# A change to a kernel

A Trainium2 kernel in raw Bass. Each change is traced through the code before it is run; then its result is given, and at the end why.

## The inputs

From the reference program:

~~~python
kernel_name = 'mk_xattn_seq_d2_seqx_r4_15ef7e'
~~~

The reference program's inputs, by name, type and shape:

~~~text
x: float32 [2, 512, 512]
ctx_2048: float32 [2, 1024, 512]
mask_Bx1xSxS2_ff0: float32 [2, 1, 512, 1024]
L0_xattn_Wq: float32 [512, 512]
L0_xattn_bq: float32 [512]
L0_xattn_Wk: float32 [512, 128]
L0_xattn_bk: float32 [128]
L0_xattn_Wv: float32 [512, 128]
L0_xattn_bv: float32 [128]
L0_xattn_Wo: float32 [512, 512]
L0_xattn_bo: float32 [512]
L0_xattn_gamma: float32 [512]
L0_xattn_beta: float32 [512]
L1_xattn_ln1_scale: float32 [512]
L1_xattn_ln1_offset: float32 [512]
L1_xattn_wq1: float32 [512, 2048]
L1_xattn_bq1: float32 [2048]
L1_xattn_wk1: float32 [512, 2048]
L1_xattn_bk1: float32 [2048]
L1_xattn_wv1: float32 [512, 2048]
L1_xattn_bv1: float32 [2048]
L1_xattn_wo1: float32 [2048, 512]
L1_xattn_bo1: float32 [512]
L1_xattn_bias_k1: float32 [1, 1, 16, 128]
L1_xattn_bias_v1: float32 [1, 1, 16, 128]
L1_xattn_ln2_scale: float32 [512]
L1_xattn_ln2_offset: float32 [512]
L1_xattn_wq2: float32 [512, 2048]
L1_xattn_bq2: float32 [2048]
L1_xattn_wk2: float32 [512, 2048]
L1_xattn_bk2: float32 [2048]
L1_xattn_wv2: float32 [512, 2048]
L1_xattn_bv2: float32 [2048]
L1_xattn_wo2: float32 [2048, 512]
L1_xattn_bo2: float32 [512]
L1_xattn_bias_k2: float32 [1, 1, 16, 128]
L1_xattn_bias_v2: float32 [1, 1, 16, 128]
L1_xattn_ln_mlp_scale: float32 [512]
L1_xattn_ln_mlp_offset: float32 [512]
L1_xattn_w_fc1: float32 [512, 2048]
L1_xattn_b_fc1: float32 [2048]
L1_xattn_w_fc2: float32 [2048, 512]
L1_xattn_b_fc2: float32 [512]
~~~

## The kernel

This version passes the check below. Parts that the changes do not touch are left out, as marked.

~~~python
from contextlib import ExitStack
import numpy as np
import concourse.bass as bass
from concourse import mybir
F32 = mybir.dt.float32
F32R = mybir.dt.float32r
BF16 = mybir.dt.bfloat16
F16 = mybir.dt.float16
ALU = mybir.AluOpType
ACT = mybir.ActivationFunctionType
AX = mybir.AxisListType
P = 128
B, L, S, D = 2, 512, 1024, 512
CT, LT, ST = D // P, L // P, S // P
KVH, GROUPS, HD = 8, 4, 16
NH0 = KVH * GROUPS
LAYERS, HEADS, KD = 2, 16, 128
PAIRS = HEADS // 2
F = 2048
FPAIRS = F // 256
# ... lines 21 to 28 left out
UNITS0 = KVP * LT
STEPS0 = UNITS0 * UNIT
RING = 2 * GROUPS
STEPS = 2 * LT
P_V, P_Q = (2, 3, 5, 6), (4, 7, 8, 9)
# ... lines 34 to 47 stand in the diff
F_Q0, F_K0, F_Q1, F_K1 = 0, (1, 2), 3, (4, 5)
FS_K0, FS_K1, FS_Q0, FS_Q1 = (0, 1), (2, 3), 4, 5
F_PAIR, V_PAIR = 6, 4
X_LAYER = HEADS - 2
QK_B = 1 + LAYERS * PAIRS + FPAIRS // 2
V_B = LAYERS * PAIRS
VO_B = 2 * LAYERS * PAIRS + FPAIRS
ROWS = 2 + LAYERS
TURNS = 1 + LAYERS
TURN_ORDER = (2, 3, 0, 1)
PASSES = ((0, 0), (0, 1), (1, 0))
def build(nc, d):
    with ExitStack() as ctx:
# ... lines 61 to 74 left out
        hT = sb("hT", [P, CT, L], F32R, 2)
# ... lines 76 to 127 left out
        wa = sb("wa", [P, 3, CT, 256], F32R, 2)
# ... lines 129 to 159 left out
        ps_s = [ctx.enter_context(nc.psum_tensor(f"ps_s{i}", [P, S], F32)) for i in range(2)]
        ps_t = [ctx.enter_context(nc.psum_tensor(f"ps_t{i}", [P, 512], F32)) for i in range(2)]
        ps_m = [ctx.enter_context(nc.psum_tensor(f"ps_m{i}", [P, 512], F32)) for i in range(2)]
# ... lines 163 to 169 left out
        qk_in, vo_in, bv_in = sem("qk_in"), sem("vo_in"), sem("bv_in")
# ... lines 171 to 178 left out
        vo_hi, vo_lo = sem("vo_hi"), sem("vo_lo")
        bank_filled = sem("bank_filled")
        bank_free = sem("bank_free")
        m_filled, m_free = sem("m_filled"), sem("m_free")
# ... lines 183 to 191 left out
        turn_filled, h_done, h_hi, h_lo = sem("turn_filled"), sem("h_done"), sem("h_hi"), sem("h_lo")
# ... lines 193 to 213 left out
        def k_half(h, i):
            return [x[:, i * 512:(i + 1) * 512] for x in kT[h]]
# ... lines 216 to 219 left out
        def bank1(n):
            return ring1[n % RING1]
# ... lines 222 to 364 left out
        def _(pool):
# ... lines 366 to 374 left out
            pool.sem_inc(vo_lo, 1)
# ... lines 376 to 379 left out
            def lo_qk(use, slot):
                pool.wait_ge(qk_hi, 2 * use + slot + 1)
                flat = [w[:, slot].rearrange("p c n -> p (c n)") for w in wa]
                lo(flat[1], stg_qk[:, slot, :], flat[0]).then_inc(qk_lo, 1)
            def lo_v(use):
                pool.wait_ge(vo_hi, use + 1)
                flat = wa[1][:, 2].rearrange("p c n -> p (c n)"), wa[0][:, 2].rearrange("p c n -> p (c n)")
                lo(flat[0], stg_vo[:].rearrange("p s n -> p (s n)"), flat[1]).then_inc(vo_lo, 1)
            def lo_o(use, w=wo):
                pool.wait_ge(vo_hi, use + 1)
                lo(w[1][:], stg_vo[:], w[0][:]).then_inc(vo_lo, 1)
# ... lines 391 to 395 left out
                nc.gpsimd.tensor_tensor(x_res[:], x_res[:], of[:].unsqueeze(1).to_broadcast([P, LT, D]),
                                        ALU.add).then_inc(row_added, 1)
            def lo_turn(k):
                for i in range(2):
# ... lines 400 to 405 stand in the diff
                for c in range(CT - 1):
                    pool.wait_ge(in_hi, b * (CT + 2) + 1 + c + 1)
                    lo(ctxT[1][:, c, :], st_ctx[:, c, :], ctxT[0][:, c, :]).then_inc(ctx_lo, 1)
                lo_w0(b * QK_B, w0q)
# ... lines 410 to 412 left out
                def value_rows(f):
                    y, pr = divmod(f, PAIRS)
                    w, at_bias = wob[f % 2], (4 * y + 3) * HEADS + 2 * pr
                    pool.wait_ge(wob_in[f % 2], 16 * (b * PAIRS + f // 2 + 1))
                    nc.gpsimd.tensor_tensor(w[:], w[:], cols[:, at_bias:at_bias + 2].unsqueeze(2)
                                            .to_broadcast([P, 2, D]), ALU.mult).then_inc(wob_scaled, 1)
                    pool.wait_ge(wob_scaled, b * V_B + f + 1)
                    for s in range(2):
                        nc.gpsimd.tensor_tensor(acc[:, y, :], acc[:, y, :], w[:, s, :], ALU.add).then_inc(acc_done, 1)
                        pool.wait_ge(acc_done, (b * V_B + f) * 2 + s + 1)
# ... lines 423 to 426 left out
                for y in range(LAYERS):
                    def lo_proj(k):
                        pool.wait_ge(proj_hi, V0 + k + 1)
                        dst = v_tiles(k)
                        lo(dst[1], proj[k % 2][:].rearrange("p (s n) -> p s n", s=2), dst[0]).then_inc(proj_lo, 1)
# ... lines 432 to 435 left out
                    def denominators(it, h):
                        hs = slice(h * LT, (h + 1) * LT)
                        pool.wait_ge(px_done, 2 * it + h + 1)
                        nc.gpsimd.tensor_tensor(z[:, hs], sums[:, hs], pext[:, hs], ALU.add).then_inc(z_done, 1)
                    f0 = y * PAIRS
                    x0, h0 = (b * LAYERS + y) * X_LAYER, (b * LAYERS + y) * HEADS
                    V0 = (b * V_B + f0) * V_PAIR
                    if y == 0:
                        lo_qk(b * QK_B + 1, 0)
# ... lines 445 to 455 stand in the diff
                        if not first:
# ... lines 457 to 474 stand in the diff
                        lo_moved(x + 1, (0, 1))
                        V0 = (b * V_B + f + 1) * V_PAIR
                        lo_proj(0)
                        lo_moved(x + 1, (2,))
                        lo_proj(1)
                    body(0, True)
# ... lines 481 to 487 stand in the diff
                lo_turn(b * TURNS + 2)
                pool.wait_ge(ln_done, (b * 3 + 3) * LT)
                pool.wait_ge(row_in, 16 * (2 * b + 2))
                add_row()
                lo_o(b * VO_B + 2 * V_B, w2[0])
# ... lines 493 to 500 left out
        def _(act):
# ... lines 502 to 506 left out
            def split_qk(use, slot):
                act.wait_ge(qk_in, 16 * (use + 1))
                copy(wa[0][:, slot].rearrange("p c n -> p (c n)"), stg_qk[:, slot, :]).then_inc(qk_hi, 1)
# ... lines 510 to 519 left out
            def turn_hi(k):
                for i, c in enumerate(TURN_ORDER):
                    act.wait_ge(h_done, CT * k + i + 1)
                    copy(hT[0][:, c, :], h_fea[:, c, :]).then_inc(h_hi, 1)
            with act.Fori(0, B) as b:
# ... lines 525 to 530 left out
                copy(hT[0][:], st_x[:]).then_inc(in_hi, 1)
# ... lines 532 to 538 left out
                def wide(i, n, col, scale):
                    act.wait_ge(bank_filled, nb + n + 1)
# ... lines 541 to 575 left out
                for t in range(STEPS0):
# ... lines 577 to 581 left out
                    if t % UNIT == GROUPS - 1 and t > UNIT:
                        u = t // UNIT - 1
                        act.wait_ge(rb0_filled, b * UNITS0 + u + 1)
                        copy(rb0[u % 2][:], ps_m[u % 2][:, P:2 * P]).then_inc(rb0_done, 1)
                act.wait_ge(rb0_filled, b * UNITS0 + UNITS0)
                copy(rb0[1][:], ps_m[1][:, P:2 * P]).then_inc(rb0_done, 1)
# ... lines 588 to 591 left out
                for y in range(LAYERS):
                    def hi_proj(n, k):
                        act.wait_ge(m_free, rt + n + RING1 + 1)
                        copy(v_tiles(k)[0], proj[k % 2][:].rearrange("p (s n) -> p s n", s=2)).then_inc(proj_hi, 1)
                    def hi_column(n, kind, h, dst):
                        act.wait_ge(m_filled, rt + n + 1)
                        act.sem_inc(apart_act, 1)
                        nc.scalar.activation(dst[0], bank1(n)[:], ACT.Identity, scale=1.0,
                                             bias=cols[:, bass.ds(at_cols + kind * HEADS + h, 1)]).then_inc(col_hi, 1)
                    def exp(t):
                        i = t % STEPS
                        act.wait_ge(nm_done, T + t + 1)
                        nc.scalar.activation(p[t % 2][:], ps_s[t % 2][:], ACT.Exp, bias=nm[:, i:i + 1],
                                             scale=SCALE1, accum_out=sums[:, i:i + 1]).then_inc(exp_done, 1)
                    def exp_moved(t, x):
                        act.wait_ge(pb_done, LT * x + t % LT + 1)
                        exp(t)
                    def turned(n, t):
                        for q in range(2):
                            act.wait_ge(m_filled, rt + n + q + 1)
                            copy(turned_in(pT[0], q, t % LT), turned_from(bank1(n + q))).then_inc(t_hi, 1)
# ... lines 613 to 616 left out
                    def extra_weights(h):
                        hs = slice(h * LT, (h + 1) * LT)
                        nc.scalar.activation(pext[:, hs], nm[:, hs], ACT.Exp).then_inc(px_done, 1)
                    def hi_c(n):
                        act.wait_ge(proj_lo, V0 + V_PAIR + 2)
                        act.wait_ge(m_filled, rt + n + 1)
                        copy(cT[0][:], bank1(n)[:]).then_inc(c_hi, 1)
                    f0 = y * PAIRS
                    x0, h0 = (b * LAYERS + y) * X_LAYER, (b * LAYERS + y) * HEADS
                    T = (b * V_B + f0) * STEPS
# ... lines 627 to 633 stand in the diff
                        split_v(b * VO_B)
                        root(b * ROWS)
                        for i in range(2):
                            hi_column(M_K0[i], 1, 0, k_half(0, i))
# ... lines 638 to 656 stand in the diff
                        it = b * V_B + f
                        T, V0 = it * STEPS, it * V_PAIR
                        rt = b * M_B + pr * M_PAIR
                        n = M_LOOP[y]
# ... lines 661 to 677 stand in the diff
                        hi_column(n + K0[1], 1, 0, k_half(0, 1))
                        hi_moved(x, (1, 2, 3))
                        exp_moved(8, x + 1)
                        hi_column(n + Q1, 0, 1, q_all(1))
                        exp_moved(9, x + 1)
# ... lines 683 to 697 left out
                    it = b * V_B + f
                    T, V0, rt = it * STEPS, it * V_PAIR, b * M_B
                    n = M_TAIL[y]
                    more = y + 1 < LAYERS
# ... lines 702 to 730 stand in the diff
                def gelu(fp):
                    act.wait_ge(g_lo, (b * FPAIRS + fp) * 2 + 2)
                    for i in range(2):
                        act.wait_ge(bank_filled, b * U_B + U_B - U_MLP + 2 * fp + i + 1)
# ... lines 735 to 752 left out
        def _(pe):
            def passes(out, lhs, rhs, n_tiles, start=True, stop=True):
                for c in range(n_tiles):
                    for i, (x, y) in enumerate(PASSES):
# ... lines 757 to 774 stand in the diff
            def turn(k, src, ready=None):
                for lt in range(LT):
                    if ready is not None:
                        pe.wait_ge(ln_done, ready + lt + 1)
                    for c in TURN_ORDER:
                        mm = nc.tensor.transpose(turned_bank(c)[:, lt * P:(lt + 1) * P],
                                                 src[:, lt, c * P:(c + 1) * P], ident[:])
                        if lt == LT - 1:
                            mm.then_inc(turn_filled, 1)
# ... lines 784 to 787 left out
            with pe.Fori(0, B) as b:
# ... lines 789 to 800 left out
                for c in range(CT):
# ... lines 802 to 805 left out
                    for i in range(2):
                        mm = add_k(i, c, 0, 1, stop=c == CT - 1)
                        if c == CT - 1:
                            mm.then_inc(bank_filled, 1)
                def project_q0(i):
                    free(nb + P_Q[i])
                    passes(ps_m[P_Q[i] % 2][:], lambda x, c: w0q[x][:, c, i * P:(i + 1) * P],
                           lambda y, c: hT[y][:, c, :], CT).then_inc(bank_filled, 1)
                def project_v0(i):
                    free(nb + P_V[i])
                    for s in range(2):
                        st = 2 * i + s
                        mm = passes(ps_m[P_V[i] % 2][:, s * 256:(s + 1) * 256],
                                    lambda x, c: ctxT[x][:, c, st * P:(st + 1) * P],
                                    lambda y, c: w0kv[y][:, c, :], CT)
                    mm.then_inc(bank_filled, 1)
# ... lines 822 to 824 left out
                pe.wait_ge(qk_lo, 2 * (b * QK_B) + 4)
# ... lines 826 to 904 left out
                for y in range(LAYERS):
                    def free1(n):
                        pe.wait_ge(m_free, rt + n + 1)
                    def freed(n):
                        pe.wait_ge(m_free, rt + n + RING1 + 1)
                    def project(n, slot, h, src, tokens):
                        free1(n)
                        passes(bank1(n)[:], lambda x, c: wa[x][:, slot, c, h * P:(h + 1) * P],
                               lambda q, c: src[q][:, c, tokens], CT).then_inc(m_filled, 1)
                    def project_k(n, h, i):
                        project(n, 1, h, ctxT, slice(i * 512, (i + 1) * 512))
                    def project_q(n, h):
                        project(n, 0, h, hT, slice(0, L))
                    def project_v(n, i):
                        free1(n)
                        for s in range(2):
                            st = 2 * i + s
                            mm = passes(bank1(n)[:, s * 256:(s + 1) * 256],
                                        lambda x, c: ctxT[x][:, c, st * P:(st + 1) * P],
                                        lambda q, c: wa[q][:, 2, c, :], CT)
                        mm.then_inc(m_filled, 1)
                    def scores(t):
                        h, lt = t // LT % 2, t % LT
                        if t >= 2:
                            pe.wait_ge(exp_done, T + t - 1)
                        for n in range(2):
                            mm = passes(ps_s[t % 2][:, n * 512:(n + 1) * 512],
                                        lambda x, c: qT[h][x][:, lt * P:(lt + 1) * P],
                                        lambda q, c: kT[h][q][:, n * 512:(n + 1) * 512], 1)
                        mm.then_inc(s_filled, 1)
                    def turned(n, t):
                        pe.wait_ge(exp_done, T + t + 1)
                        for q in range(2):
                            free1(n + q)
                            for s in range(4):
                                st = 4 * q + s
                                mm = nc.tensor.transpose(bank1(n + q)[:, s * P:(s + 1) * P],
                                                         p[t % 2][:, st * P:(st + 1) * P], ident[:])
                            mm.then_inc(m_filled, 1)
                    def values(n, h, x=None):
                        free1(n)
                        out = bank1(n)[:].rearrange("p (t j n) -> p t j n", t=LT, j=4)
                        for st in range(ST):
                            if st % 2 == 0:
                                if h == 0:
                                    pe.wait_ge(proj_lo, V0 + st // 2 + 3)
                                if x is not None and st == 0:
                                    pe.wait_ge(moved_lo, 4 * x + 8)
                            for i, (a, c) in enumerate(PASSES):
                                mm = nc.tensor.matmul(out, v[a][:, st, h * P:(h + 1) * P],
# ... lines 955 to 957 left out
                        mm.then_inc(m_filled, 1)
                    def output(ns, h, of, lts):
                        freed(of)
                        for n, lt in zip(ns, lts):
                            free1(n)
                            passes(bank1(n)[:], lambda x, c: cT[x][:, lt * P:(lt + 1) * P],
                                   lambda q, c: wo[q][:, h, :], 1).then_inc(m_filled, 1)
                    f0 = y * PAIRS
# ... lines 966 to 973 stand in the diff
                        for i in range(2):
                            project_k(M_K0[i], 0, i)
                        pe.wait_ge(bank_free, nb + U_PROJ0 + LT + 2)
                        for i in range(2):
                            project_k(M_K1[i], 1, i)
                        pe.wait_ge(vo_lo, b * VO_B + 2)
# ... lines 980 to 1014 stand in the diff
                        project_k(n + K0[0], 0, 0)
                        project_k(n + K0[1], 0, 1)
                        pe.wait_ge(vo_lo, b * VO_B + 2 * f + 3)
                        output([n + o for o in OUT0], 0, n + PV0, range(LT))
# ... lines 1019 to 1028 left out
                        pe.wait_ge(vo_lo, b * VO_B + 2 * f + 4)
# ... lines 1030 to 1035 left out
                    it = b * V_B + f
                    T, V0, rt = it * STEPS, it * V_PAIR, b * M_B
                    n = M_TAIL[y]
                    more = y + 1 < LAYERS
                    out0, out1 = ([n + o for o in (L_OUT0 if more else E_OUT0)],
                                  [n + o for o in (L_OUT1 if more else E_OUT1)])
                    freed(n - M_PAIR + K1[1])
                    scores(4)
# ... lines 1044 to 1074 stand in the diff
                def hidden(fp):
                    slot = fp % 2
# ... lines 1077 to 1086 stand in the diff
                        pe.wait_ge(g_lo, (b * FPAIRS + fp) * 2 + i + 3)
                        for lt in range(LT):
                            mm = passes(ps_s[lt // 2][:, (lt % 2) * 512:(lt % 2 + 1) * 512],
                                        lambda x, c: gT[fp % 2][i][x][:, lt * P:(lt + 1) * P],
                                        lambda q, c: w2[fp % 2][q][:, i, :], 1,
                                        start=fp == 0 and i == 0, stop=fp == FPAIRS - 1 and i == 1)
                    mm.then_inc(mlp_out, 1)
# ... lines 1094 to 1099 left out
        def _(dve):
# ... lines 1101 to 1120 left out
            def summed(add, free, n):
                for lt in range(LT + 1):
                    if lt < LT:
                        add(lt)
                    if lt > 0:
                        dve.wait_ge(free, n + lt)
                        apart()
                        mm = nc.vector.bn_stats(stats[:, lt - 1, :], x_res[:, lt - 1, :])
                link(mm)
                apart()
            def norm(k, eps, between):
                for lt in range(LT):
                    mm = nc.vector.bn_aggr(mean_var[:, lt, :], stats[:, lt, :])
# ... lines 1134 to 1160 left out
            with dve.Fori(0, B) as b:
# ... lines 1162 to 1246 left out
                for y in range(LAYERS):
                    def column(kind, h):
                        return cols[:, bass.ds(at_cols + kind * HEADS + h, 1)]
                    def lo_column(n, k, kind, h, dst):
                        dve.wait_ge(col_hi, F0 + k + 1)
                        nc.vector.scalar_tensor_tensor(out=dst[1], in0=bank1(n)[:], scalar=column(kind, h),
                                                       in1=f32(dst[0]), op0=ALU.add, op1=sub).then_inc(m_free, 1)
                    def add_bv(n, k):
                        dve.wait_ge(m_filled, rt + n + 1)
                        dve.wait_ge(proj_lo, V0 + k + 1)
                        nc.vector.tensor_tensor(proj[k % 2][:].rearrange("p (s n) -> p s n", s=2),
                                                bank1(n)[:].rearrange("p (s n) -> p s n", s=2),
                                                bv_row[:].unsqueeze(1).to_broadcast([P, 2, 256]), ALU.add)\
                            .then_inc(m_free, 1)
                    def maxima(t):
                        i = t % STEPS
                        dve.wait_ge(s_filled, T + t + 1)
                        nc.vector.tensor_reduce(nmx[:, i:i + 1], ps_s[t % 2][:], AX.X, ALU.max, negate=True)\
                            .then_inc(raw_done, 1)
                        dve.wait_ge(raw_done, T + t + 1)
                        nc.vector.tensor_scalar(nm[:, i:i + 1], nmx[:, i:i + 1], 0.0, SCALE1,
                                                ALU.min, ALU.mult).then_inc(nm_done, 1)
                    def turned(n, t, k):
                        for q in range(2):
                            dve.wait_ge(t_hi, h0 + k + 2 * (t % LT) + q + 1)
                            nc.vector.tensor_tensor(turned_in(pT[1], q, t % LT), turned_from(bank1(n + q)),
                                                    f32(turned_in(pT[0], q, t % LT)), sub).then_inc(m_free, 1)
                    def blocks(t, x):
# ... lines 1275 to 1278 left out
                        dve.wait_ge(exp_done, T + t + 1)
# ... lines 1280 to 1282 left out
                    def lo_c(n, g):
                        dve.wait_ge(c_hi, h0 + g + 1)
                        nc.vector.tensor_tensor(cT[1][:], bank1(n)[:], f32(cT[0][:]), sub).then_inc(m_free, 1)
                    def denominators(h):
                        hs = slice(h * LT, (h + 1) * LT)
                        dve.wait_ge(z_done, 2 * it + h + 1)
                        nc.vector.reciprocal(r[:, hs], z[:, hs]).then_inc(den_done, 1)
                    def output(ns, h, lts):
                        dve.wait_ge(den_done, 2 * it + h + 1)
                        for n, lt in zip(ns, lts):
                            dve.wait_ge(m_filled, rt + n + 1)
                            t = h * LT + lt
                            nc.vector.scalar_tensor_tensor(
                                out=x_res[:, lt, :], in0=bank1(n)[:], scalar=r[:, t:t + 1],
                                in1=x_res[:, lt, :], op0=ALU.mult, op1=ALU.add).then_inc(m_free, 1)
                    f0 = y * PAIRS
                    it = b * V_B + f0
# ... lines 1300 to 1306 stand in the diff
                                lo_column(M_K0[i], FS_K0[i], 1, 0, k_half(0, i))
                        norm(b * ROWS, EPS0, k0)
                        dve.wait_ge(rows0_in, 16 * (b + 1))
                        apart()
                        for i, (col, op) in enumerate(((mean_var[:, :, 0], sub), (lnv[:, 4, :], ALU.mult))):
                            for lt in range(LT):
                                mm = nc.vector.scalar_tensor_tensor(
# ... lines 1314 to 1316 left out
                            if i == 0:
                                for j in range(2):
                                    lo_column(M_K1[j], FS_K1[j], 1, 1, k_half(1, j))
                        apart()
                        for lt in range(LT):
                            mm = nc.vector.bn_stats(stats[:, lt, :], x_res[:, lt, :])
# ... lines 1323 to 1365 stand in the diff
                        output([n + o for o in OUT0], 0, range(LT))
                        maxima(8)
                        lo_column(n + Q1, F_Q1, 0, 1, q_all(1))
                        maxima(9)
# ... lines 1370 to 1377 left out
                        blocks(11, x + 1)
                        lo_column(n + K1[1], F_K1[1], 1, 1, k_half(1, 1))
                        output([n + o for o in OUT1], 1, range(LT))
                        V0 = (it + 1) * V_PAIR
# ... lines 1382 to 1390 stand in the diff
                    more = y + 1 < LAYERS
                    out0, out1 = ([n + o for o in (L_OUT0 if more else E_OUT0)],
                                  [n + o for o in (L_OUT1 if more else E_OUT1)])
                    at_cols = (y + 1) * 4 * HEADS
                    maxima(4)
# ... lines 1396 to 1420 stand in the diff
                features(b * TURNS + 2, LAYERS * 2 * CT)
                for fp in range(FPAIRS):
                    for i in range(2):
                        dve.wait_ge(g_hi, (b * FPAIRS + fp) * 2 + i + 1)
# ... lines 1425 to 1482 left out
~~~

## The check

Each version is built for the chip and then run in the instruction-level simulator with its race detector on. The run must end, and the outputs must be finite and agree with the reference within bounds. A version can fail by a data race, a semaphore race, a deadlock, NaN or inf, wrong values, a read of memory that it has not written, or a refusal by the build. The simulator fills memory that was never written with NaN and refuses most reads of bytes that still belong to an earlier tile.

## Change 1, to the kernel above

~~~diff
--- before.py
+++ after.py
@@ -34,14 +34,15 @@
 U_PROJ0, U_MLP = 10, 2 * FPAIRS
 U_B = U_PROJ0 + LT + U_MLP
 M_K0, M_K1, M_V, M_START0 = (0, 1), (2, 3), (4, 5), 6
-S_Q0, S_Q1, S_T, M_START = 0, 1, (2, 4, 6, 8), 10
+S_Q0, S_Q1, S_V2, S_V3, S_T, M_START = 0, 1, 2, 7, (3, 5, 8, 10), 12
 V2, V3, PV0, Q0, K0, OUT0 = 0, 1, 2, 3, (4, 5), (6, 7, 8, 9)
 Q1, K1, PV1, OUT1, V, M_PAIR = 10, (11, 13), 12, (14, 15, 16, 17), (18, 19), 20
-L_V2, L_V3, L_K0, L_PV0, L_T0, L_T1, L_OUT0, L_T2 = 0, 1, (2, 3), 4, 5, 7, (9, 10, 16, 17), 11
-L_K1, L_T3, L_PV1, L_OUT1, L_V, M_LAST = (13, 19), 14, 18, (20, 21, 22, 23), (24, 25), 26
-E_V2, E_V3, E_PV0, E_T0, E_T1, E_OUT0, E_T2, E_T3 = 0, 1, 2, 3, 5, (7, 8, 13, 14), 9, 11
+L_V2, L_V3, L_PV0, L_T0, L_T1, L_OUT0, L_T2, L_T3 = 0, 1, 2, 3, 5, (7, 8, 9, 10), 11, 13
+L_K0, L_PV1, L_OUT1, L_K1, L_V, M_LAST = (15, 17), 16, (18, 19, 20, 21), (22, 23), (24, 25), 26
+E_V2, E_V3, E_PV0, E_T0, E_T1, E_OUT0, E_T2, E_T3 = 0, 1, 2, 3, 5, (7, 8, 9, 14), 10, 12
 E_PV1, E_OUT1, M_END = 15, (16, 17, 18, 19), 20
-M_LOOP = [M_START0 + M_START, M_START0 + 2 * M_START + (PAIRS - 1) * M_PAIR + M_LAST]
+M_S = [M_START0, M_START0 + M_START - 2 + PAIRS * M_PAIR - M_PAIR + M_LAST]
+M_LOOP = [m + M_START - 2 for m in M_S]
 M_TAIL = [m + (PAIRS - 1) * M_PAIR for m in M_LOOP]
 M_B = M_TAIL[-1] + M_END
 RING1 = 4
@@ -400,6 +401,7 @@
                     pool.wait_ge(h_hi, CT * k + i + 1)
                     c = TURN_ORDER[i]
                     lo(hT[1][:, c, :], h_fea[:, c, :], hT[0][:, c, :]).then_inc(h_lo, 1)
+                pool.wait_ge(h_lo, CT * (k + 1))
             with pool.Fori(0, B) as b:
                 pool.wait_ge(in_hi, b * (CT + 2) + 1)
                 lo(w0kv[1][:], st_kv[:], w0kv[0][:]).then_inc(kv_lo, 1)
@@ -445,11 +447,14 @@
                         lo_qk(b * QK_B + 1, 1)
                         lo_v(b * VO_B)
                     lo_proj(0)
-                    lo_proj(1)
+                    if y == 0:
+                        lo_proj(1)
                     lo_turn(b * TURNS + y)
                     pool.wait_ge(ln_done, (b * 3 + y + 1) * LT)
                     pool.wait_ge(row1_made, LAYERS * b + y + 1)
                     add_row(rows1[y])
+                    for k in range(1 + (y == 0), V_PAIR):
+                        lo_proj(k)
                     def pair(pr, first):
                         f = f0 + pr
                         x = x0 + 2 * pr
@@ -457,18 +462,16 @@
                             lo_moved(x - 1, (3,))
                         denominators(b * V_B + f, 0)
                         return f, x
-                    def rest(f, x):
-                        nonlocal V0
-                        V0 = (b * V_B + f) * V_PAIR
-                        lo_proj(2)
-                        lo_proj(3)
-                        lo_qk(b * QK_B + 2 + f, 0)
-                        lo_qk(b * QK_B + 2 + f, 1)
-                        lo_o(b * VO_B + 2 * f + 1)
                     def body(pr, first):
                         nonlocal V0
                         f, x = pair(pr, first)
-                        rest(f, x)
+                        if not first:
+                            V0 = (b * V_B + f) * V_PAIR
+                            lo_proj(2)
+                            lo_proj(3)
+                        for slot in range(2):
+                            lo_qk(b * QK_B + 2 + f, slot)
+                        lo_o(b * VO_B + 2 * f + 1)
                         denominators(b * V_B + f, 1)
                         lo_moved(x, range(4))
                         lo_v(b * VO_B + 2 * f + 2)
@@ -481,7 +484,11 @@
                     with pool.Fori(1, PAIRS - 1) as pr:
                         body(pr, False)
                     f, x = pair(PAIRS - 1, False)
-                    rest(f, x)
+                    V0 = (b * V_B + f) * V_PAIR
+                    for i in range(2):
+                        lo_qk(b * QK_B + 2 + f, i)
+                        lo_proj(2 + i)
+                    lo_o(b * VO_B + 2 * f + 1)
                     denominators(b * V_B + f, 1)
                     if y + 1 < LAYERS:
                         lo_v(b * VO_B + 2 * f + 2)
@@ -627,7 +634,7 @@
                     V0 = (b * V_B + f0) * V_PAIR
                     rt = b * M_B
                     at_cols = y * 4 * HEADS
-                    s0 = M_LOOP[y] - M_START
+                    s0 = M_S[y]
                     if y == 0:
                         split_qk(b * QK_B + 1, 0)
                         split_qk(b * QK_B + 1, 1)
@@ -638,19 +645,31 @@
                         for i in range(2):
                             hi_column(M_K1[i], 1, 1, k_half(1, i))
                     root(b * ROWS + 1 + y)
-                    for i in range(2):
-                        hi_proj(M_V[i] if y == 0 else M_TAIL[y - 1] + L_V[i], i)
+                    if y == 0:
+                        for i in range(2):
+                            hi_proj(M_V[i], i)
+                    else:
+                        for i in range(2):
+                            hi_column(M_TAIL[0] + L_K1[i], 1, 1, k_half(1, i))
+                        hi_proj(M_TAIL[0] + L_V[0], 0)
                     turn_hi(b * 3 + y)
+                    if y > 0:
+                        hi_proj(M_TAIL[0] + L_V[1], 1)
                     hi_column(s0 + S_Q0, 0, 0, q_all(0))
                     hi_column(s0 + S_Q1, 0, 1, q_all(1))
                     exp(0)
                     exp(1)
-                    for t in range(LT):
-                        turned(s0 + S_T[t], t)
-                        if t + 2 < LT:
-                            exp(t + 2)
-                        if t + 3 == LT:
-                            extra_weights(0)
+                    hi_proj(s0 + S_V2, 2)
+                    turned(s0 + S_T[0], 0)
+                    exp(2)
+                    turned(s0 + S_T[1], 1)
+                    exp(3)
+                    extra_weights(0)
+                    hi_proj(s0 + S_V3, 3)
+                    turned(s0 + S_T[2], 2)
+                    turned(s0 + S_T[3], 3)
+                    exp(4)
+                    exp(5)
                     def body(pr, first):
                         nonlocal T, V0, rt, at_cols
                         f, x = f0 + pr, x0 + 2 * pr
@@ -661,17 +680,20 @@
                         at_cols = y * 4 * HEADS + pr * 2 + 2
                         if not first:
                             hi_moved(x - 1, (3,))
-                        exp_moved(4, x)
-                        hi_proj(n + V2, 2)
-                        exp_moved(5, x)
-                        hi_proj(n + V3, 3)
+                            exp_moved(4, x)
+                            hi_proj(n + V2, 2)
+                            exp_moved(5, x)
+                            hi_proj(n + V3, 3)
+                        else:
+                            hi_c(n + PV0)
                         exp_moved(6, x)
                         split_qk(b * QK_B + 2 + f, 0)
                         split_qk(b * QK_B + 2 + f, 1)
                         exp_moved(7, x)
                         extra_weights(1)
                         split_o(b * VO_B + 2 * f + 1)
-                        hi_c(n + PV0)
+                        if not first:
+                            hi_c(n + PV0)
                         hi_column(n + Q0, 0, 0, q_all(0))
                         hi_column(n + K0[0], 1, 0, k_half(0, 0))
                         hi_moved(x, (0,))
@@ -702,29 +724,27 @@
                     at_cols = (y + 1) * 4 * HEADS
                     hi_moved(x - 1, (3,))
                     exp_moved(4, x)
+                    split_qk(b * QK_B + 2 + f, 0)
                     hi_proj(n + L_V2, 2)
                     exp_moved(5, x)
+                    split_qk(b * QK_B + 2 + f, 1)
                     hi_proj(n + L_V3, 3)
-                    split_qk(b * QK_B + 2 + f, 0)
-                    split_qk(b * QK_B + 2 + f, 1)
                     split_o(b * VO_B + 2 * f + 1)
-                    if more:
-                        for i in range(2):
-                            hi_column(n + L_K0[i], 1, 0, k_half(0, i))
                     hi_c(n + (L_PV0 if more else E_PV0))
                     turned(n + (L_T0 if more else E_T0), 4)
                     exp(6)
                     turned(n + (L_T1 if more else E_T1), 5)
                     exp(7)
                     extra_weights(1)
-                    turned(n + (L_T2 if more else E_T2), 6)
                     if more:
                         split_v(b * VO_B + 2 * f + 2)
-                        hi_column(n + L_K1[0], 1, 1, k_half(1, 0))
+                    turned(n + (L_T2 if more else E_T2), 6)
                     turned(n + (L_T3 if more else E_T3), 7)
+                    if more:
+                        hi_column(n + L_K0[0], 1, 0, k_half(0, 0))
                     hi_c(n + (L_PV1 if more else E_PV1))
                     if more:
-                        hi_column(n + L_K1[1], 1, 1, k_half(1, 1))
+                        hi_column(n + L_K0[1], 1, 0, k_half(0, 1))
                 root(b * ROWS + 3)
                 turn_hi(b * 3 + 2)
                 split_o(b * VO_B + 2 * V_B, w2[0])
@@ -757,18 +777,18 @@
                         mm = nc.tensor.matmul(out, lhs(x, c), rhs(y, c), start=start and c == 0 and i == 0,
                                               stop=stop and c == n_tiles - 1 and i == 2)
                 return mm
-            def normed(out, w, k, h_left=False):
-                def mm(i, c, x, first, last):
-                    h = hT[x[1]][:, c, :] if h_left is False else hT[x[1]][:, c, h_left]
-                    l, r = (w(x[0], c), h) if h_left is False else (h, w(x[0], c))
-                    return nc.tensor.matmul(out, l, r, start=first, stop=last)
+            def normed(outs, ws, k):
                 for i, c in enumerate(TURN_ORDER):
                     pe.wait_ge(h_hi, CT * k + i + 1)
-                    mm(i, c, (0, 0), i == 0, False)
-                    mm(i, c, (1, 0), False, False)
+                    for out, w in zip(outs, ws):
+                        for x in range(2):
+                            nc.tensor.matmul(out, w(x, c), hT[0][:, c, :], start=i == 0 and x == 0, stop=False)
                 pe.wait_ge(h_lo, CT * (k + 1))
-                for i, c in enumerate(TURN_ORDER):
-                    last = mm(i, c, (0, 1), False, i == CT - 1)
+                last = []
+                for out, w in zip(outs, ws):
+                    for i, c in enumerate(TURN_ORDER):
+                        mm = nc.tensor.matmul(out, w(0, c), hT[1][:, c, :], start=False, stop=i == CT - 1)
+                    last.append(mm)
                 return last
             def free(n):
                 pe.wait_ge(bank_free, n + 1)
@@ -966,8 +986,7 @@
                     it = b * V_B + f0
                     x0, h0 = (b * LAYERS + y) * X_LAYER, (b * LAYERS + y) * HEADS
                     T, V0, rt = it * STEPS, it * V_PAIR, b * M_B
-                    s0 = M_LOOP[y] - M_START
-                    head = y * HEADS
+                    s0 = M_S[y]
                     if y == 0:
                         pe.wait_ge(qk_lo, 2 * (b * QK_B + 1) + 4)
                         pe.wait_ge(row1_made, LAYERS * (b + 1))
@@ -980,35 +999,47 @@
                         for i in range(2):
                             project_v(M_V[i], i)
                     turn(b * TURNS + y, h_tok, (b * 3 + y) * LT)
-                    free1(s0 + S_Q0)
-                    normed(bank1(s0 + S_Q0)[:], lambda x, c: wa[x][:, 0, c, 0:P], b * TURNS + y).then_inc(m_filled, 1)
-                    project_q(s0 + S_Q1, 1)
+                    if y > 0:
+                        project_v(M_TAIL[0] + L_V[1], 1)
+                    for n in (s0 + S_Q0, s0 + S_Q1):
+                        free1(n)
+                    for mm in normed([bank1(s0 + S_Q0)[:], bank1(s0 + S_Q1)[:]],
+                                     [lambda x, c, h=h: wa[x][:, 0, c, h * P:(h + 1) * P] for h in range(2)],
+                                     b * TURNS + y):
+                        mm.then_inc(m_filled, 1)
                     freed(s0 + S_Q0)
                     scores(0)
                     scores(1)
+                    project_v(s0 + S_V2, 2)
                     turned(s0 + S_T[0], 0)
                     scores(2)
                     turned(s0 + S_T[1], 1)
                     scores(3)
+                    project_v(s0 + S_V3, 3)
                     turned(s0 + S_T[2], 2)
                     turned(s0 + S_T[3], 3)
+                    freed(s0 + S_Q1)
+                    scores(4)
+                    scores(5)
                     def body(pr, first):
-                        nonlocal T, V0, rt, head
+                        nonlocal T, V0, rt
                         f, x = f0 + pr, x0 + 2 * pr
                         it = b * V_B + f
                         T, V0, rt = it * STEPS, it * V_PAIR, b * M_B + pr * M_PAIR
-                        head = y * HEADS + 2 * pr + 2
                         n = M_LOOP[y]
-                        freed(s0 + S_Q1 if first else n - M_PAIR + K1[1])
-                        scores(4)
-                        project_v(n + V2, 2)
-                        scores(5)
-                        project_v(n + V3, 3)
+                        if first:
+                            freed(s0 + S_T[3] + 1)
+                            values(n + PV0, 0)
+                        else:
+                            freed(n - M_PAIR + K1[1])
+                            scores(4)
+                            project_v(n + V2, 2)
+                            scores(5)
+                            project_v(n + V3, 3)
                         scores(6)
                         scores(7)
-                        if first:
-                            freed(s0 + S_T[3] + 1)
-                        values(n + PV0, 0, None if first else x - 1)
+                        if not first:
+                            values(n + PV0, 0, x - 1)
                         pe.wait_ge(qk_lo, 2 * (b * QK_B + 2 + f) + 3)
                         project_q(n + Q0, 0)
                         pe.wait_ge(qk_lo, 2 * (b * QK_B + 2 + f) + 4)
@@ -1044,31 +1075,31 @@
                     project_v(n + L_V2, 2)
                     scores(5)
                     project_v(n + L_V3, 3)
+                    scores(6)
+                    scores(7)
+                    values(n + (L_PV0 if more else E_PV0), 0, x - 1)
+                    turned(n + (L_T0 if more else E_T0), 4)
+                    turned(n + (L_T1 if more else E_T1), 5)
+                    pe.wait_ge(vo_lo, b * VO_B + 2 * f + 3)
+                    lts = LT if more else LT - 1
+                    output(out0[:lts], 0, n + (L_PV0 if more else E_PV0), range(lts))
+                    turned(n + (L_T2 if more else E_T2), 6)
+                    turned(n + (L_T3 if more else E_T3), 7)
                     if more:
                         pe.wait_ge(qk_lo, 2 * (b * QK_B + 2 + f) + 4)
-                        for i in range(2):
-                            project_k(n + L_K0[i], 0, i)
-                    values(n + (L_PV0 if more else E_PV0), 0, x - 1)
-                    turned(n + (L_T0 if more else E_T0), 4)
-                    scores(6)
-                    turned(n + (L_T1 if more else E_T1), 5)
-                    pe.wait_ge(vo_lo, b * VO_B + 2 * f + 3)
-                    output(out0[0:2], 0, n + (L_PV0 if more else E_PV0), (0, 1))
-                    scores(7)
-                    turned(n + (L_T2 if more else E_T2), 6)
-                    if more:
-                        project_k(n + L_K1[0], 1, 0)
-                    turned(n + (L_T3 if more else E_T3), 7)
-                    output(out0[2:4], 0, n + (L_PV0 if more else E_PV0), (2, 3))
+                        project_k(n + L_K0[0], 0, 0)
+                    else:
+                        output(out0[lts:], 0, n + E_PV0, range(lts, LT))
                     freed(n + (L_T3 if more else E_T3) + 1)
                     values(n + (L_PV1 if more else E_PV1), 1)
                     if more:
-                        project_k(n + L_K1[1], 1, 1)
+                        project_k(n + L_K0[1], 0, 1)
                     output(out1, 1, n + (L_PV1 if more else E_PV1), range(LT))
                     if more:
+                        for i in range(2):
+                            project_k(n + L_K1[i], 1, i)
                         pe.wait_ge(vo_lo, b * VO_B + 2 * f + 4)
-                        for i in range(2):
-                            project_v(n + L_V[i], i)
+                        project_v(n + L_V[0], 0)
                 n0 = nb + U_B - U_MLP
                 turn(b * TURNS + 2, h_tok, (b * 3 + 2) * LT)
                 pe.wait_ge(m_free, (b + 1) * M_B + RING1)
@@ -1077,10 +1108,13 @@
                     pe.wait_ge(qk_lo, 2 * (b * QK_B + 1 + V_B + fp // 2) + slot + 3)
                     for i in range(2):
                         free(n0 + 2 * fp + i)
-                        w = lambda x, c: wa[x][:, slot, c, i * P:(i + 1) * P]
-                        mm = (normed(ps_m[i][:], w, b * TURNS + 2) if fp == 0 and i == 0 else
-                              passes(ps_m[i][:], w, lambda q, c: hT[q][:, c, :], CT))
-                        mm.then_inc(bank_filled, 1)
+                    ws = [lambda x, c, i=i: wa[x][:, slot, c, i * P:(i + 1) * P] for i in range(2)]
+                    if fp == 0:
+                        for mm in normed([ps_m[i][:] for i in range(2)], ws, b * TURNS + 2):
+                            mm.then_inc(bank_filled, 1)
+                        return
+                    for i in range(2):
+                        passes(ps_m[i][:], ws[i], lambda q, c: hT[q][:, c, :], CT).then_inc(bank_filled, 1)
                 def product(fp):
                     pe.wait_ge(vo_lo, b * VO_B + 2 * V_B + fp + 2)
                     for i in range(2):
@@ -1300,7 +1334,7 @@
                     x0, h0 = (b * LAYERS + y) * X_LAYER, (b * LAYERS + y) * HEADS
                     F0, T, V0, rt = it * F_PAIR, it * STEPS, it * V_PAIR, b * M_B
                     at_cols = y * 4 * HEADS
-                    s0 = M_LOOP[y] - M_START
+                    s0 = M_S[y]
                     if y == 0:
                         def k0():
                             for i in range(2):
@@ -1323,43 +1357,62 @@
                         link(mm)
                         apart()
                     def v01():
-                        dve.wait_ge(bv_in, 16 * (it + 1))
-                        for i in range(2):
-                            add_bv(M_V[i] if y == 0 else M_TAIL[y - 1] + L_V[i], i)
+                        if y == 0:
+                            dve.wait_ge(bv_in, 16 * (it + 1))
+                            for i in range(2):
+                                add_bv(M_V[i], i)
                     norm(b * ROWS + 1 + y, EPS1, v01)
                     tokens_normal()
+                    if y > 0:
+                        for i in range(2):
+                            lo_column(M_TAIL[0] + L_K1[i], FS_K1[i], 1, 1, k_half(1, i))
+                        dve.wait_ge(bv_in, 16 * (it + 1))
+                        add_bv(M_TAIL[0] + L_V[0], 0)
                     features(b * TURNS + y, y * 2 * CT)
+                    if y > 0:
+                        add_bv(M_TAIL[0] + L_V[1], 1)
                     lo_column(s0 + S_Q0, FS_Q0, 0, 0, q_all(0))
                     lo_column(s0 + S_Q1, FS_Q1, 0, 1, q_all(1))
                     maxima(0)
                     maxima(1)
+                    add_bv(s0 + S_V2, 2)
                     turned(s0 + S_T[0], 0, 0)
                     maxima(2)
                     turned(s0 + S_T[1], 1, 0)
                     maxima(3)
+                    add_bv(s0 + S_V3, 3)
                     turned(s0 + S_T[2], 2, 0)
                     turned(s0 + S_T[3], 3, 0)
+                    maxima(4)
+                    blocks(4, x0)
+                    maxima(5)
+                    blocks(5, x0)
                     dve.wait_ge(row_added, b * ROWS + 3 + y)
                     apart()
-                    def body(pr):
+                    def body(pr, first):
                         nonlocal it, F0, T, V0, rt, at_cols
                         f, x = f0 + pr, x0 + 2 * pr
                         it = b * V_B + f
                         F0, T, V0, rt = (it + 1) * F_PAIR, it * STEPS, it * V_PAIR, b * M_B + pr * M_PAIR
                         n = M_LOOP[y]
                         at_cols = y * 4 * HEADS + pr * 2 + 2
-                        maxima(4)
-                        add_bv(n + V2, 2)
-                        maxima(5)
-                        blocks(4, x)
-                        add_bv(n + V3, 3)
-                        blocks(5, x)
+                        if first:
+                            denominators(0)
+                            lo_c(n + PV0, 2 * pr)
+                        else:
+                            maxima(4)
+                            add_bv(n + V2, 2)
+                            maxima(5)
+                            blocks(4, x)
+                            add_bv(n + V3, 3)
+                            blocks(5, x)
                         maxima(6)
                         maxima(7)
                         blocks(6, x)
                         blocks(7, x)
-                        denominators(0)
-                        lo_c(n + PV0, 2 * pr)
+                        if not first:
+                            denominators(0)
+                            lo_c(n + PV0, 2 * pr)
                         lo_column(n + Q0, F_Q0, 0, 0, q_all(0))
                         lo_column(n + K0[0], F_K0[0], 1, 0, k_half(0, 0))
                         lo_column(n + K0[1], F_K0[1], 1, 0, k_half(0, 1))
@@ -1382,9 +1435,9 @@
                         dve.wait_ge(bv_in, 16 * (it + 2))
                         add_bv(n + V[0], 0)
                         add_bv(n + V[1], 1)
-                    body(0)
+                    body(0, True)
                     with dve.Fori(1, PAIRS - 1) as pr:
-                        body(pr)
+                        body(pr, False)
                     it = b * V_B + f0 + PAIRS - 1
                     F0, T, V0, rt = (it + 1) * F_PAIR, it * STEPS, it * V_PAIR, b * M_B
                     n = M_TAIL[y]
@@ -1396,25 +1449,24 @@
                     add_bv(n + L_V2, 2)
                     maxima(5)
                     add_bv(n + L_V3, 3)
-                    if more:
-                        for i in range(2):
-                            lo_column(n + L_K0[i], FS_K0[i], 1, 0, k_half(0, i))
+                    maxima(6)
+                    maxima(7)
                     denominators(0)
                     lo_c(n + (L_PV0 if more else E_PV0), HEADS - 2)
                     turned(n + (L_T0 if more else E_T0), 4, LT * 2)
-                    maxima(6)
                     turned(n + (L_T1 if more else E_T1), 5, LT * 2)
-                    output(out0[0:2], 0, (0, 1))
-                    maxima(7)
+                    lts = LT if more else LT - 1
+                    output(out0[:lts], 0, range(lts))
                     turned(n + (L_T2 if more else E_T2), 6, LT * 2)
+                    turned(n + (L_T3 if more else E_T3), 7, LT * 2)
                     if more:
-                        lo_column(n + L_K1[0], FS_K1[0], 1, 1, k_half(1, 0))
-                    turned(n + (L_T3 if more else E_T3), 7, LT * 2)
-                    output(out0[2:4], 0, (2, 3))
+                        lo_column(n + L_K0[0], FS_K0[0], 1, 0, k_half(0, 0))
+                    else:
+                        output(out0[lts:], 0, range(lts, LT))
                     denominators(1)
                     lo_c(n + (L_PV1 if more else E_PV1), HEADS - 1)
                     if more:
-                        lo_column(n + L_K1[1], FS_K1[1], 1, 1, k_half(1, 1))
+                        lo_column(n + L_K0[1], FS_K0[1], 1, 0, k_half(0, 1))
                     summed(lambda lt: output(out1[lt:lt + 1], 1, [lt]), m_free, rt + out1[0] + RING1)
                 norm(b * ROWS + 3, EPS1, lambda: None)
                 tokens_normal()
~~~

### Trace

1. Hunks in order.
- Constants: `S_V2`, `S_V3` enter the start block. The tail is renumbered, and `M_S` replaces `M_LOOP[y] - M_START`.
- Pool: a wait on `h_lo` after `lo_turn`; `lo_proj` calls move ahead of the first pair; the tail mixes `lo_qk` and `lo_proj`.
- ACT: for y=1 the K1 columns and V[0] come before `turn_hi`, V[1] after it. `exp(4)` and `exp(5)` move before the loop, `hi_c` leads the first body, and the tail is reordered.
- PE: `normed` fills two banks at once. The start block, first body, tail and `hidden(0)` follow the new order; `head` is removed.
- DVE: the same reorder for `add_bv`, `lo_column`, `maxima`, `blocks`, `lo_c` and `output`.

2. Numbering, y=0. K0 0,1; K1 2,3; V 4,5; `M_S[0]`=6. Q0 6, Q1 7, V2 8, T0 9-10, T1 11-12, V3 13, T2 14-15, T3 16-17. `M_LOOP[0]`=6+12-2=16, so the first body's PV0 is 18, with offsets 0 and 1 skipped. `M_TAIL[0]`=156. `M_S[1]`=6+12-2+160-20+26=182, which equals 156+26. `M_LOOP[1]`=192, `M_TAIL[1]`=332, `M_B`=352, a multiple of 4. No number is missing or doubled.

3. Tail numbering. L: V2 0, V3 1, PV0 2, T0 3-4, T1 5-6, OUT0 7-10, T2 11-12, T3 13-14, K0 15, PV1 16, K0 17, OUT1 18-21, K1 22-23, V 24-25. PE fills in exactly this order, and DVE increments `m_free` in the same order. E: OUT0 7,8,9; T2 10-11; T3 12-13; OUT0 14; PV1 15; OUT1 16-19. With `lts`=3, both engines split the output at the same place. The counters agree.

4. `normed`. The products are w0·hT0, w1·hT0 and w0·hT1, the same three as `PASSES`. Start is only at i=0, x=0; stop is on the last product with hT[1]. Two groups are open together, at 6 and 7 (later 182 and 183), in ring banks 2 and 3. The PSUM page says a `first_mm` clears only its own bank, so neither clears the other. `m_filled` rises for Q0, then Q1. `free1(7)` needs use 3 freed, and K1[1] is freed right after the earlier norm.

5. Is `p` overwritten early? ACT runs `exp(2)` after `turned(...,0)`, whose `m_filled` waits prove that PE has transposed p[0]; `exp(3)` follows `turned(...,1)`. `exp(4)` and `exp(5)` follow `turned` 2 and 3. In the first body `exp_moved(6, x)` waits for `pb_done` 4x+3. That is `blocks(4)` if the counter starts at 2; its start is left out, but at x=0 the unchanged threshold pattern fits only that. `exp(4)` no longer waits on `pb_done`, yet `exp(0)` already overwrites the same p[0] with no such wait. Earlier `blocks` reads precede `nm_done` on DVE's strict FIFO.

6. Does the start block cycle? PE `scores(4)` needs `exp_done` T+3 and Q1 freed. DVE `maxima(4)` comes after T3, ACT `exp(4)` needs that maximum, and `blocks(4)` needs `exp(4)`. `scores(5)` needs only `exp(3)`, so `maxima(5)` after `blocks(4)` is served. In the first body, PV0 needs `proj_lo` V0+6 and T3 freed. Pool does `lo_proj(2)` and `lo_proj(3)` before `pair`, while DVE's `lo_c` needs only `c_hi`. `scores(6)` follows PV0 with `exp(4)` done. This chain ends.

7. The `proj` slots. `add_bv(8,2)` waits for V0+3, meaning lo 0 with the two-slot start; `add_bv(13,3)` waits for V0+4, meaning lo 1. For y=1 Pool issues lo 0, `lo_turn`, `add_row`, then lo 1-3. `add_row` needs `ln_done`, which precedes every one of DVE's new calls. V0 on Pool still holds pair f0 for y=0 and y=1. Reuse of both slots is covered.

8. Layer turn, y=1. PE issues K1 178, 179 and V 180, then waits on `ln_done`. Those fills need 174, 175 and 176 freed, all OUT1 rows freed by `summed`. DVE runs norm and `tokens_normal`, then the columns for 178 and 179, then `add_bv` 180, then `features`. ACT runs root, two columns, `hi_proj` 180, then `turn_hi`. PE fills 181 after the turn (177 freed) and DVE takes it after `features`. 182 and 183 need 178 and 179 freed, already done. No cycle.

9. Which PSUM banks does `turn` write? It uses `turned_bank(c)`, and that body is left out. If it were the ring, PE would overwrite K1 before `lo_column` reads it, and the first write of Q1 could meet an unread turned bank. `TURN_ORDER` = (2, 3, 0, 1) leaves that possible. Against it, `turn` takes no ring wait, and the MLP's `m_free` wait stands after its `turn`. A helper distinct from `bank1` also suits the four 512-column halves of `ps_s`. With `ps_s`, the last readers are `exp(7)` and `maxima(7)`, covered by `turned(...,7)` waiting on `exp_done` T+8, and `scores(0)` waits for Q0 freed, after `features`. The printed lines show no clash, but this place remains unproved.

10. Column semaphores. In the tail F0=(7+1)*6=48 with FS 0,1 for K0. At y=1 F0=8*6=48 with FS 2,3 for K1 and then 4,5. ACT writes K0[0], K0[1], K1[0], K1[1], Q0, Q1. `at_cols` is 64 in both places. kT[1] is rewritten only after the fill of 178, behind `scores(7)` on PE; kT[0] has no reader in the tail.

11. Weights. Tail `split_qk(…,0)` after `exp_moved(4)`: scores(4) comes after `freed(n - M_PAIR + K1[1])`, so slots 0 and 1 have been read. `split_v` follows T1's fill, which is behind V3 on PE. `split_o` follows V3 freed, behind the previous OUT1. PE waits for `qk_lo` before K0[0] and for `vo_lo` 2f+4 before V[0]; both serve the later K1, V[1] and both Q reads. The DMA queue's waits are left out.

12. Tail cycle. DVE `maxima(6)` and `maxima(7)` precede `lo_c`, and PE has issued scores 6 and 7 before PV0, waiting only for exps 4 and 5. T0 needs `exp(4)`, T2 needs `exp(6)`, and ACT does `exp(6)` after T0. cT[0] is rewritten for PV1 only after OUT0 on PE, including E's use 14. pT is rewritten at T0 only after PV0's fill.

13. `x_res`. The `row_added` wait still stands before DVE's first body, hence before `output`; the moved `maxima` and `blocks` do not touch `x_res`. For `hidden(0)`, `free` on both banks needs only earlier frees, and its increments keep their order. Pool's added `h_lo` wait is met by two increments of its own and two by DVE in `features`.

14. Weighing. Numbering, slot reuse and progress all close. The riskiest new access is PE's turn while K1 and V[0] are still unread in the ring. It is safe if `turned_bank` is in `ps_s`, closed there by `pe.wait_ge(exp_done, T + t + 1)` for t=7; otherwise a data race would come first. The forecast is a pass, with that reservation.

Verdict before the run: it passes the check (chance of passing: 71 in 100).

### Result

The version passed the check.

## Why change 1 passed

A near version deadlocked:

~~~text
DeadlockException: Deadlock detected!
simulate(): machine quiescent with 9 timeline(s) still parked — deadlock:
  Core 0: ACT waits for DVE, DVE waits for ACT.
  The program has branches, so an instruction said to be still to come may never run.
  Core 0: ACT is stuck at I-3587 (Activation, kernel.py:611): nm_done (Sem164) is 6 and must be >= 7. DVE I-13582 (TensorScalarPtr, kernel.py:1298) adds 1 on each pass of its loop, and DVE is stuck in that loop at I-13688; 47 more instructions would add to it.
[cut]
~~~

From that version to this one:

~~~diff
--- before.py
+++ after.py
@@ -685,4 +685,6 @@
                             exp_moved(5, x)
                             hi_proj(n + V3, 3)
+                        else:
+                            hi_c(n + PV0)
                         exp_moved(6, x)
                         split_qk(b * QK_B + 2 + f, 0)
@@ -691,5 +693,6 @@
                         extra_weights(1)
                         split_o(b * VO_B + 2 * f + 1)
-                        hi_c(n + PV0)
+                        if not first:
+                            hi_c(n + PV0)
                         hi_column(n + Q0, 0, 0, q_all(0))
                         hi_column(n + K0[0], 1, 0, k_half(0, 0))
~~~

The easiest place to break is the first loop body. DVE there runs `denominators(0)` and `lo_c(n + PV0, 2 * pr)` before `maxima(6)`, and `lo_c` waits on `c_hi`, which only ACT's `hi_c` raises. ACT must therefore issue `hi_c(n + PV0)` before `exp_moved(6, x)`, whose `exp` waits for `nm_done` T + 7. The new `else: hi_c(n + PV0)` does this. PE matches: `values(n + PV0, 0)` comes before `scores(6)`, and the V2 and V3 projections that it needs are already in the start block.

The near version left ACT's `hi_c` after `split_o` in the first body too. Its message fits: ACT I-3587 finds `nm_done` at 6, the six maxima 0 to 5 of the start block, and needs 7. DVE is stuck at I-13688, likely `lo_c`'s wait on `c_hi`; the printed part does not name that wait. ACT waits for `maxima(6)`, and DVE waits for the `hi_c` behind `exp(6)`.

The deciding rule comes from the code: two in-order streams must place a producer before any wait that depends on its consumer. The message confirms the cycle. The later trips keep `maxima(6)` before `lo_c` and `exp(6)` before `hi_c`, so they agree as well.

On a chip. No chip run of this version is shown, and a pass in the simulator leaves that open.

The trace in hindsight. The forecast was right. Step 6 decided it but left a gap: it says "DVE's `lo_c` needs only `c_hi`" and "This chain ends" without placing ACT's `hi_c` before `exp(6)`; only step 1 notes that `hi_c` leads the first body. The recounts hold: `M_S[1]` 182, `M_B` 352, and exp 6 waiting for `pb_done` 4x+3. Step 5 inferred the `pb_done` start of 2, and step 9 guessed at `turned_bank`, whose body is left out. The pass settles that no race arises there in the simulator, not which bank is used.

To carry over. When the order of work is changed for only the first trip of a loop split over engines, write each engine's order for that trip side by side and check that every producer (here `hi_c`) stands before the wait that its consumer's engine feeds later (here `exp(6)` on `nm_done`).
